# A change to a kernel

A Trainium2 kernel in raw Bass. Each change is traced through the code before it is run; then its result is given, and at the end why.

## The inputs

From the reference program:

~~~python
kernel_name = 'mk_decoder_postln_d2_seqx_r4_0fb831'
~~~

The reference program's inputs, by name, type and shape:

~~~text
x: float32 [8, 256, 256]
ctx_1024: float32 [8, 256, 256]
L0_attn_Wq: float32 [256, 256]
L0_attn_Wk: float32 [256, 256]
L0_attn_Wv: float32 [256, 256]
L0_attn_Wo: float32 [256, 256]
L0_attn_bo: float32 [256]
L0_attn_ln_g: float32 [256]
L0_attn_ln_b: float32 [256]
L0_attn_q_gamma: float32 [64]
L0_attn_k_gamma: float32 [64]
L0_xattn_wq_w: float32 [256, 1024]
L0_xattn_wq_b: float32 [1024]
L0_xattn_wk_w: float32 [256, 1024]
L0_xattn_wk_b: float32 [1024]
L0_xattn_wv_w: float32 [256, 1024]
L0_xattn_wv_b: float32 [1024]
L0_xattn_mk: float32 [1, 128, 1024]
L0_xattn_mv: float32 [1, 128, 1024]
L0_xattn_wo_w: float32 [1024, 256]
L0_xattn_wo_b: float32 [256]
L0_ffn_gamma: float32 [256]
L0_ffn_beta: float32 [256]
L0_ffn_Wr: float32 [256, 8]
L0_ffn_br: float32 [8]
L0_ffn_W1: float32 [8, 256, 1024]
L0_ffn_b1: float32 [8, 1024]
L0_ffn_W2: float32 [8, 1024, 256]
L0_ffn_b2: float32 [8, 256]
L1_attn_A_log: float32 [256, 16]
L1_attn_D: float32 [256]
L1_attn_dt_proj_w: float32 [256, 64]
L1_attn_dt_proj_b: float32 [256]
L1_attn_x_proj_w: float32 [64, 256]
L1_attn_B_proj_w: float32 [16, 256]
L1_attn_C_proj_w: float32 [16, 256]
L1_xattn_Wq: float32 [256, 256]
L1_xattn_bq: float32 [256]
L1_xattn_Wk: float32 [256, 256]
L1_xattn_bk: float32 [256]
L1_xattn_Wv: float32 [256, 256]
L1_xattn_bv: float32 [256]
L1_xattn_Wo: float32 [256, 256]
L1_xattn_bo: float32 [256]
L1_ffn_Wg: float32 [256, 8]
L1_ffn_Wu: float32 [8, 256, 512]
L1_ffn_Wd: float32 [8, 512, 256]
L1_ffn_W1: float32 [256, 512]
L1_ffn_W2: float32 [512, 256]
~~~

## The kernel

This version passes the check below. Parts that the changes do not touch are left out, as marked.

~~~python
import concourse.bass as bass
from concourse import mybir
from contextlib import ExitStack
ALU = mybir.AluOpType
ACT = mybir.ActivationFunctionType
AX = mybir.AxisListType
TOP_K = 2
SLOTS = 256
LN_EPS = 1e-5
RMS_EPS = 1e-8
SCALE = 64 ** -0.5
DT_MIN, DT_MAX = 0.001, 0.1
def attention_layers(nc, sems, x_in, ctx_in, x, empty, w):
    fp32, fp32r = mybir.dt.float32, mybir.dt.float32r
    B, S, D = x_in.shape
# ... lines 16 to 21 left out
    NS = B * U0
    UNITS = NS + B * UX
# ... lines 24 to 28 left out
    with ctx:
        def sb(n, shape, dt=fp32):
            return ctx.enter_context(nc.sbuf_tensor(f"a_{n}", shape, dt))
# ... lines 32 to 72 left out
        ident = sb("ident", [128, 128])
# ... lines 74 to 95 left out
        def pt_at(v):
            u = v - T_LAG
            return u if 0 <= u < UNITS and (u >= NS or u % 2 == 1) else None
        def pair_at(v, lag):
            return (v - lag) // 4 if v >= lag and (v - lag) % 4 == 0 and (v - lag) // 4 < UNITS // 4 else None
# ... lines 101 to 125 left out
        FIRST, END = -24, UNITS + 18
# ... lines 127 to 219 left out
        with nc.Block() as block:
# ... lines 221 to 254 left out
            def _(pool):
                nc.gpsimd.memset(ident[:], 0.0).then_inc(s_gc, 1)
                nc.gpsimd.memset(minus_half[:], -0.5).then_inc(s_gc, 1)
                pool.wait_ge(s_gc, 2)
                nc.gpsimd.affine_select(out=ident[:], in_=ident[:], compare_op=ALU.not_equal, fill=1.0, base=0,
# ... lines 260 to 275 left out
                for v in range(FIRST, END):
                    t, r = v // U0, v % U0
                    if 0 <= v - N_LAG < UNITS:
# ... lines 279 to 302 left out
            def _(act):
# ... lines 304 to 360 left out
                for v in range(FIRST, END):
# ... lines 362 to 372 left out
                    if 0 <= v < UNITS:
# ... lines 374 to 386 left out
            def _(dve):
# ... lines 388 to 451 left out
                for v in range(FIRST, END):
                    t, r = v // U0, v % U0
                    if v % 2 == 0 and 0 <= v < UNITS:
# ... lines 455 to 458 left out
                    if u % 2 == 0 and 0 <= u < UNITS:
# ... lines 460 to 523 left out
            def _(pe):
# ... lines 525 to 532 left out
                def transposed(bank, src):
                    for k in range(KD):
                        for s in range(ND):
                            last = nc.tensor.transpose(bank[:, k * S + s * 128:k * S + s * 128 + 128], src[:, s, k * 128:k * 128 + 128], ident[:])
# ... lines 537 to 555 left out
                def transpose_weights(u):
# ... lines 557 to 565 left out
                    for g, at in units:
                        for k in range(keys_of(u) // 128):
                            last = nc.tensor.transpose(pt_bank(n)[:, at + k * 128:at + k * 128 + 128], pexp[:, g % RING, k * 128:k * 128 + 128], ident[:])
# ... lines 569 to 587 left out
                def run_job(kind, b, part, parts):
# ... lines 589 to 602 left out
                    elif kind in ("qkT0", "qkT1"):
                        s = int(kind[3])
                        pe.wait_ge(qk_normed, 2 * b + s + 1)
                        for k in range(4):
                            last = nc.tensor.transpose(bank[:, k * 128:k * 128 + 128], sq[:, s, k * 128:k * 128 + 128], ident[:])
# ... lines 608 to 641 left out
                for v in range(FIRST, END):
                    if v == NS:
                        pe.wait_ge(s_bias, 80)
                    if v % 2 == 0 and 0 <= v < UNITS:
# ... lines 646 to 654 left out
def moe_layer(nc, block, sems, name, x, x_out, ready, arrivals, early_loads, w_router, b_router, ln_rows, w_up, b_up, w_down, b_down, table, results, act, shared, renorm):
    fp32, fp32r, i32, u32 = mybir.dt.float32, mybir.dt.float32r, mybir.dt.int32, mybir.dt.uint32
    D = x.shape[2]
# ... lines 658 to 705 left out
    def rows_ready(eng):
        for of, count in ready:
            eng.wait_ge(of, count)
    ctx = ExitStack()
    with ctx:
        def sb(n, shape, dt=fp32):
            return ctx.enter_context(nc.sbuf_tensor(f"{name}_{n}", shape, dt))
# ... lines 713 to 723 left out
        ident = sb("ident", [128, 128])
# ... lines 725 to 856 left out
        def _(sp):
# ... lines 858 to 914 left out
            for of, count in last_landed:
                sp.wait_ge(of, count)
# ... lines 917 to 931 left out
        def _(pool):
            rows_ready(pool)
            nc.gpsimd.memset(ident[:], 0.0).then_inc(s_ident, 1)
            pool.wait_ge(s_ident, 1)
            nc.gpsimd.affine_select(out=ident[:], in_=ident[:], compare_op=ALU.not_equal, fill=1.0, base=0,
# ... lines 937 to 1025 left out
        def _(act_e):
            rows_ready(act_e)
            def take_root(cols, count):
                act_e.wait_ge(s_var, count)
# ... lines 1030 to 1451 left out
        def _(pe):
# ... lines 1453 to 1472 left out
            for t in range(TT):
# ... lines 1474 to 1477 left out
                for k in range(KD):
                    last = nc.tensor.transpose(ps_h[t % 2][:, k * 128:(k + 1) * 128], (x[:, t, :] if ln_rows is None else xn_of(t))[:, k * 128:(k + 1) * 128], ident[:])
# ... lines 1480 to 1514 left out
            def transposes(j):
# ... lines 1516 to 1519 left out
                for k in range(KD):
                    for s in range(parts_of(j)):
                        row = xrow[:, b, s, k * 128:(k + 1) * 128] if routed(j) else x[:, 2 * j + s, k * 128:(k + 1) * 128]
                        last = nc.tensor.transpose(ps_t[:, k * SLOTS + s * 128:k * SLOTS + (s + 1) * 128], row, ident[:])
# ... lines 1524 to 1589 left out
def state_space_and_linear_layers(nc, block, sems, used_sems, x, arrivals, early, S, w, ctx_in, lw):
    fp32 = mybir.dt.float32
    TT, D = x.shape[1:]
    T, KD = TT * 128, D // 128
    N = w["a_log"].shape[2]
    R = w["dt_w"].shape[0]
    W = 512
    CH, NB, TC = T // W, W // S, W // 128
    UNITS = CH * N
    H_RING, HC_RING, BC_RING, I_RING, LAG, PERIOD = 4, 4, 5, 3, 2, 7
# ... lines 1600 to 1605 left out
    def experts_done(eng):
        for of, count in last_landed:
            eng.wait_ge(of, count)
    ctx = ExitStack()
    with ctx:
        def sb(n, shape, dt=fp32):
            return ctx.enter_context(nc.sbuf_tensor(f"s_{n}", shape, dt))
# ... lines 1613 to 1618 left out
        ident = sb("ident", [128, 128])
# ... lines 1620 to 1623 left out
        hc = sb("hc", [128, HC_RING, KD * W])
# ... lines 1625 to 1652 left out
        filler = hc[:, HC_RING - 1, 0:W]
        decay_ps = [ctx.enter_context(nc.psum_tensor(f"s_dps{n}", [128, W], fp32)) for n in range(3)]
# ... lines 1655 to 1664 left out
        EVAC_AT, BEHIND_JOBS = 1, {2: "Y0", 3: "Y1", 8: "X0", 9: "X1", 10: "Z0", 11: "Z1"}
# ... lines 1666 to 1670 left out
        assert PERIOD * (SEQS + 1) < UNITS
# ... lines 1672 to 1676 left out
        for u in range(UNITS):
# ... lines 1678 to 1691 left out
        inp_ready = sem("inp_ready"); decayed = sem("decayed"); scanned = sem("scanned")
# ... lines 1693 to 1722 left out
        def _(pool):
            experts_done(pool)
            nc.gpsimd.memset(ident[:], 0.0).then_inc(s_gc, 1)
# ... lines 1726 to 1730 left out
            nc.gpsimd.affine_select(out=ident[:], in_=ident[:], compare_op=ALU.not_equal, fill=1.0, base=0,
# ... lines 1732 to 1787 left out
            for u in range(UNITS):
                c, n = u // N, u % N
                pool.wait_ge(scanned, 2 * u + 2)
# ... lines 1791 to 1793 left out
                if u >= HC_RING:
                    pool.wait_ge(pe_summed, u - HC_RING + 1)
                nc.gpsimd.tensor_tensor(halves(hc[:, u % HC_RING, :]), halves(h[:, u % H_RING, :]),
# ... lines 1797 to 1824 left out
        def _(act):
# ... lines 1826 to 1850 left out
            def decays(u, k):
# ... lines 1852 to 1856 left out
                if half >= 3:
                    act.wait_ge(scanned, half - 2)
                nc.scalar.activation(after_first(decay_ps[half % 3][:]), after_first(delta[:, k, cols(c)]), ACT.Exp,
# ... lines 1860 to 1935 left out
            for u in range(UNITS):
                c, n = u // N, u % N
                if u + 1 < UNITS:
                    decays(u + 1, 0)
                    if u + 2 < UNITS:
# ... lines 1941 to 1973 left out
        def _(dve):
# ... lines 1975 to 1986 left out
            def inputs(u):
                c, n = u // N, u % N
                dve.wait_ge(b_copied, u + 1)
                if u >= I_RING:
                    dve.wait_ge(scanned, 2 * (u - I_RING) + 2)
# ... lines 1992 to 1994 left out
            def row_statistics(c, z):
                dve.wait_ge(j_act, COUNT[f"Y1.{c}"]) if z == "y" else dve.wait_ge(j_dve, SUMMED(c))
# ... lines 1997 to 2057 left out
            for n in range(3):
                nc.vector.memset(decay_ps[n][:].rearrange("p (a s) -> p a s", s=S)[:, :, 0:1], 0.0).then_inc(cut, 1)
# ... lines 2060 to 2073 left out
            for k in range(KD):
                last = nc.vector.tensor_scalar(diag[:, k, :], ident[:], dskip[:, k:k + 1], None, ALU.mult)
# ... lines 2076 to 2081 left out
            for u in range(UNITS):
                c, n = u // N, u % N
                if u >= 1 and u + 1 < UNITS:
# ... lines 2085 to 2095 left out
                for k in range(KD):
# ... lines 2097 to 2099 left out
                    nc.vector.tensor_tensor_scan(h[:, u % H_RING, of], decay_ps[(2 * u + k) % 3][:], inp[:, u % I_RING, of], 0.0, ALU.mult, ALU.add).then_inc(scanned, 1)
# ... lines 2101 to 2124 left out
        def _(pe):
# ... lines 2126 to 2134 left out
            def columns(c, half):
                bank = start(f"T{half}.{c}")
                pe.wait_ge(m_norm, half + 1 if c == 0 else c + 2)
                for t in range(2):
                    for k in range(KD):
                        at = t * 256 + k * 128
                        last = nc.tensor.transpose(bank[:, at:at + 128], x[:, c * TC + half * 2 + t, k * 128:k * 128 + 128], ident[:])
# ... lines 2142 to 2152 left out
            def accumulate(u):
# ... lines 2154 to 2156 left out
                pe.wait_ge(weighted, u + 1)
                for k in range(KD):
                    last = nc.tensor.matmul(y_ps[:, k * W:(k + 1) * W], ident[:], hc[:, u % HC_RING, k * W:(k + 1) * W], start=(n == 0), stop=False)
                last.then_inc(pe_summed, 1)
                if n == N - 1:
                    for k in range(KD):
                        last = nc.tensor.matmul(y_ps[:, k * W:(k + 1) * W], diag[:, k, :], xT[:, k, cols(c)], start=False, stop=True)
                    last.then_inc(y_total, 1)
            def rows_back(c, half):
                bank = start(f"Y{half}.{c}")
                pe.wait_ge(y_copied, c + 1 + half * (c == LAST))
                for t in range(2):
                    for k in range(KD):
                        at = t * 256 + k * 128
                        of = k * W + (half * 2 + t) * 128
                        last = nc.tensor.transpose(bank[:, at:at + 128], ysum[:, c % 2, of:of + 128], ident[:])
                last.then_inc(j_raw, 1)
            def columns_again(c, half):
                bank, b = start(f"X{half}.{c}"), 2 * c + half
                if c < LAST:
                    pe.wait_ge(s_norm["y"], c + 1)
                else:
                    pe.wait_ge(f_norm, half + 1)
                for k in range(KD):
                    for t in range(ND):
                        at = k * S + t * 128
                        last = nc.tensor.transpose(bank[:, at:at + 128], x[:, b * ND + t, k * 128:k * 128 + 128], ident[:])
                last.then_inc(j_raw, 1)
            def attended(c, half):
                bank, b = start(f"Z{half}.{c}"), 2 * c + half
                pe.wait_ge(j_act, max(COUNT[f"X{half}.{c}"], COUNT[f"LW.{b}"]))
                for t in range(ND):
                    for k in range(KD):
                        last = nc.tensor.matmul(bank[:, t * D:t * D + D], xnT[:, half, k, t * 128:t * 128 + 128], w2[:, b, k, :], start=(k == 0), stop=(k == KD - 1))
                last.then_inc(j_raw, 1)
            def behind(c, job):
                {"Y": rows_back, "X": columns_again, "Z": attended}[job[0]](c, int(job[1]))
            def linear(job, b):
                bank = start(f"{job}.{b}")
                if job == "LcT":
                    pe.wait_ge(cx_in[b % 2], 16 * (b // 2) + 16)
                    for k in range(KD):
                        for t in range(ND):
                            at = k * S + t * 128
                            last = nc.tensor.transpose(bank[:, at:at + 128], cx[:, b % 2, t, k * 128:k * 128 + 128], ident[:])
                elif job == "Lk":
                    pe.wait_ge(j_act, COUNT[f"LcT.{b}"])
                    for m in range(KD):
                        for k in range(KD):
                            last = nc.tensor.matmul(bank[:, m * S:m * S + S], lwk[:, k, m * 128:m * 128 + 128], cT[:, k, :], start=(k == 0), stop=(k == KD - 1))
                elif job == "Lv":
                    for t in range(ND):
                        for k in range(KD):
                            last = nc.tensor.matmul(bank[:, t * D:t * D + D], cT[:, k, t * 128:t * 128 + 128], lwv[:, k, :], start=(k == 0), stop=(k == KD - 1))
                elif job == "LkR":
                    pe.wait_ge(k_soft, b + 1)
                    for t in range(ND):
                        for m in range(KD):
                            at = t * D + m * 128
                            last = nc.tensor.transpose(bank[:, at:at + 128], kT[:, m, t * 128:t * 128 + 128], ident[:])
                elif job == "Lc":
                    pe.wait_ge(j_act, COUNT[f"LkR.{b}"])
                    for m in range(KD):
                        of = slice(m * 128, m * 128 + 128)
                        for t in range(ND):
                            last = nc.tensor.matmul(bank[:, of], lv[:, t, of], kR[:, t, of], start=(t == 0), stop=(t == ND - 1))
                elif job == "LM":
                    pe.wait_ge(masked, b + 1)
                    for m in range(KD):
                        last = nc.tensor.matmul(bank[:, m * D:m * D + D], cmT[:, m, :], lwo[:, m, :], start=True, stop=True)
                elif job == "LW":
                    pe.wait_ge(j_act, COUNT[f"LM.{b}"])
                    for m in range(KD):
                        for k in range(KD):
                            last = nc.tensor.matmul(bank[:, m * D:m * D + D], lwq[:, k, m * 128:m * 128 + 128], cwo[:, k, :], start=(k == 0), stop=(k == KD - 1))
                else:
                    nc.tensor.matmul(bank[:, 0:D], ident[:], lbo[:], start=True, stop=False)
                    for k in range(KD):
                        last = nc.tensor.matmul(bank[:, 0:D], lbq[:, k:k + 1].to_broadcast([128, 128]), cwo[:, k, :], start=False, stop=(k == KD - 1))
                last.then_inc(j_raw, 1)
# ... lines 2237 to 2242 stand in the diff
            columns(0, 0)
            keep_clock(2)
            columns(0, 1)
            keep_clock(1)
            pe.wait_ge(early_loaded, 80)
            projected(0)
            steps(0, 0)
            nc.tensor.matmul(b_ps[:], ident[:, 0:1].to_broadcast([128, 128]), rbc[:, cols(0)], start=True, stop=True).then_inc(b_copied, 1)
            steps(0, 1)
            for u in range(UNITS):
                c, n = u // N, u % N
                if u == 1:
                    pe.wait_ge(l_w, 144)
                if u == N:
                    pe.wait_ge(diag_ready, 1)
                if u >= LAG:
                    accumulate(u - LAG)
                if c + 1 < CH and n in AHEAD_JOBS:
                    what = AHEAD_JOBS[n]
                    if what[0] == "T":
                        columns(c + 1, int(what[1]))
                    elif what[0] == "R":
                        projected(c + 1)
                    else:
                        steps(c + 1, int(what[1]))
                if c >= 1 and n in BEHIND_JOBS:
                    behind(c - 1, BEHIND_JOBS[n])
                for job, b in linear_jobs_at(u):
# ... lines 2271 to 2278 stand in the diff
    B, S, D = a["x"].shape
    T = B * S
    E = a["wr0"].shape[1]
    rows = (TOP_K * T + E * 127) // 128 * 128
    tables = [nc.dram_tensor(f"table{n}", (T + 1, D), fp32).ap() for n in range(2)]
    results = [nc.dram_tensor(f"results{n}", (2 * T + rows, D), fp32).ap() for n in range(2)]
    flat = lambda t: t.rearrange("a s d -> (a s) d")
    sems = []
    def layer_ends():
        with nc.Block() as block:
            @block.gpsimd
            def _(pool):
                nc.clear_and_free_semaphores(sems)
        sems.clear()
    with nc.sbuf_tensor("tokens", [128, T // 128, D], fp32) as tokens:
        attention_layers(nc, sems, a["x"], a["ctx"], tokens, tables, a)
        layer_ends()
        with nc.Block() as block:
            with ExitStack() as ctx:
                sb = lambda n, shape: ctx.enter_context(nc.sbuf_tensor(n, shape, fp32))
                arrived = sb("arrived", [128, T // 128, TOP_K, D])
                early = {"proj": sb("proj", [128, D // 128, 128]), "dtw": sb("dtw", [128, D]), "dtb": sb("dtb", [128, D // 128]),
                         "dskip": sb("dskip", [128, D // 128]), "neg_a": sb("neg_a", [128, D // 128, a["a_log"].shape[2]]), "done": nc.alloc_semaphore("early_loaded")}
                R = a["dt_w"].shape[0]
                early_loads = [(early["proj"][:], a["proj"]), (early["dtw"][128 - R:128, :], a["dt_w"]), (early["dtb"][:], a["dt_b"]),
                               (early["dskip"][:], a["d"]), (early["neg_a"][:], a["a_log"])]
                arrivals = (arrived, [slice(0, 2), slice(2, 4), slice(4, 8), slice(8, 12), slice(12, 16)], [nc.alloc_semaphore(f"arrived{n}") for n in range(5)])
                expert_sems = []
                last_landed = moe_layer(nc, block, expert_sems, "m0", tokens, None, [], arrivals, (early_loads, early["done"]), a["wr0"], a["br0"], (a["g0"], a["b0"]), a["up0"], a["bup0"],
                                        a["down0"], a["bdown0"], tables[0], results[0], ACT.Relu, False, False)
                rows_done = state_space_and_linear_layers(nc, block, sems, expert_sems, tokens, arrivals, (early, last_landed), S, a, a["ctx"], {n[2:]: t for n, t in a.items() if n.startswith("l_")})
            moe_layer(nc, block, sems, "m1", tokens, flat(out), rows_done, None, None, a["wr1"], None, None, a["up1"], None, a["down1"], None,
                      tables[1], results[1], ACT.Gelu, True, True)
def kernel(**inputs):
    import numpy as np
    import concourse.bacc as bacc
    from concourse.bass_utils import run_bass_kernel_spmd
    g = {k: np.asarray(v) for k, v in inputs.items()}
    def tiles(a):
        *e, k, n = a.shape
        return np.moveaxis(a.reshape(*e, k // 128, 128, n), -3, -2)
    def column(a):
        return a.reshape(-1, 128).T
    A, X, F0, F1, M, L = "L0_attn_", "L0_xattn_", "L0_ffn_", "L1_ffn_", "L1_attn_", "L1_xattn_"
    heads = 128 // g[A + "q_gamma"].shape[0]
    blocks = np.kron(np.eye(8, dtype=np.float32), np.ones((16, 16), np.float32))
    arrays = {
        "x": g["x"], "ctx": g["ctx_1024"],
        "wqkv": tiles(np.concatenate([g[A + "Wq"].T, g[A + "Wk"].T, g[A + "Wv"].T], 1)), "wo0": tiles(g[A + "Wo"].T), "bo0": g[A + "bo"],
        "ln_g": column(g[A + "ln_g"]), "ln_b": column(g[A + "ln_b"]),
        "qg": np.concatenate([g[A + "q_gamma"]] * heads)[:, None], "kg": np.concatenate([g[A + "k_gamma"]] * heads)[:, None],
        "wq": tiles(g[X + "wq_w"]), "wk": tiles(g[X + "wk_w"]), "wv": tiles(g[X + "wv_w"]), "wox": tiles(g[X + "wo_w"]),
        "bqx": column(g[X + "wq_b"]), "bkx": column(g[X + "wk_b"]), "bvx": g[X + "wv_b"], "box": g[X + "wo_b"],
        "mk": tiles(g[X + "mk"][0].T), "mvx": g[X + "mv"][0],
        "wr0": g[F0 + "Wr"], "br0": g[F0 + "br"], "g0": g[F0 + "gamma"], "b0": g[F0 + "beta"],
        "up0": tiles(g[F0 + "W1"]), "bup0": np.moveaxis(g[F0 + "b1"].reshape(8, -1, 128), 1, 2), "down0": tiles(g[F0 + "W2"]), "bdown0": g[F0 + "b2"],
        "proj": tiles(np.concatenate([g[M + "B_proj_w"], g[M + "C_proj_w"], g[M + "B_proj_w"], g[M + "C_proj_w"], g[M + "x_proj_w"]]).T), "dt_w": g[M + "dt_proj_w"].T,
        "dt_b": column(g[M + "dt_proj_b"]), "d": column(g[M + "D"]), "a_log": tiles(g[M + "A_log"]),
        "l_wq": tiles(g[L + "Wq"]), "l_wk": tiles(g[L + "Wk"].T), "l_wv": tiles(g[L + "Wv"].T), "l_wo": tiles(g[L + "Wo"].T),
        "l_bq": column(g[L + "bq"]), "l_bk": column(g[L + "bk"]), "l_bv": column(g[L + "bv"]), "l_bo": g[L + "bo"],
        "l_mask": np.stack([blocks, blocks], 1),
        "wr1": g[F1 + "Wg"], "up1": tiles(np.concatenate([g[F1 + "Wu"], g[F1 + "W1"][None]])),
        "down1": tiles(np.concatenate([g[F1 + "Wd"], g[F1 + "W2"][None]])),
    }
    nc = bacc.Bacc("TRN2", target_bir_lowering=False, num_devices=1)
    arrays = {f"in_{n}": np.ascontiguousarray(v) for n, v in arrays.items()}
    a = {n[3:]: nc.dram_tensor(n, v.shape, mybir.dt.from_np(v.dtype), kind="ExternalInput").ap() for n, v in arrays.items()}
    out = nc.dram_tensor("out", g["x"].shape, mybir.dt.float32, kind="ExternalOutput").ap()
    decoder(nc, a, out)
    r = run_bass_kernel_spmd(nc, [arrays], core_ids=[0])
    return r.results[0]["out"]
~~~

## The check

Each version is built for the chip and then run in the instruction-level simulator with its race detector on. The run must end, and the outputs must be finite and agree with the reference within bounds. A version can fail by a data race, a semaphore race, a deadlock, NaN or inf, wrong values, a read of memory that it has not written, or a refusal by the build. The simulator fills memory that was never written with NaN and refuses most reads of bytes that still belong to an earlier tile.

## Change 1, to the kernel above

~~~diff
--- before.py
+++ after.py
@@ -2237,6 +2237,9 @@
             def keep_clock(count):
                 for n in range(count):
                     nc.tensor.matmul(y_ps[:, 0:W], ident[:], filler, start=True, stop=True)
+            def occupy(count):
+                for n in range(count):
+                    nc.tensor.matmul(decay_ps[0][:, 0:D], ident[:], hc[:, HC_RING - 1, 0:D], start=True, stop=True)
             experts_done(pe)
             pe.wait_ge(s_gc, 6)
             keep_clock(6)
@@ -2271,8 +2274,12 @@
                     linear(job, b)
             for u in range(UNITS - LAG, UNITS):
                 accumulate(u)
+            pe.wait_ge(scanned, 2 * UNITS)
             for job in BEHIND_JOBS.values():
                 behind(CH - 1, job)
+                if job == "Y1":
+                    occupy(14)
+            occupy(20)
     return [(f_norm, 4)]
 def decoder(nc, a, out):
     fp32 = mybir.dt.float32
~~~

### Trace

1. The diff, in order.
 - Hunk 1 defines `occupy(count)`: PE matmuls into `decay_ps[0][:, 0:D]`, stationary `ident`, moving `hc[:, HC_RING - 1, 0:D]`, with start and stop both set and no `then_inc`.
 - Hunk 2a adds `pe.wait_ge(scanned, 2 * UNITS)` after the accumulate tail.
 - Hunk 2b adds `occupy(14)` after job Y1 of the last chunk.
 - Hunk 2c adds `occupy(20)` after the whole `BEHIND_JOBS` loop, as the last PE work of this layer.

2. Operands. D is 256, since `transpose` uses two 128-column blocks with `t * 256 + k * 128`. The output is 256 fp32 columns = 1 KiB of a `[128, W]` tensor with W = 512, which is one 2 KiB bank. The stationary operand is 128x128 and the moving operand 128x256, both in SBUF and fp32. The Trainium skill allows up to 512 fp32 columns in one bank, so every operand is legal.

3. Can the new wait hang? `accumulate(UNITS - 1)` already runs `pe.wait_ge(weighted, u + 1)` with value UNITS. Pool's multiply for u = UNITS - 1 follows `pool.wait_ge(scanned, 2 * u + 2)`, which is 2 * UNITS. DVE increments `scanned` once for each of the KD = 2 scans per unit, so 2 * UNITS is reached exactly. The wait asks only for what the preceding accumulate already needed. No cycle arises.

4. Who else touches `decay_ps[0]` at occupy(14)? ACT writes `decay_ps[half % 3]` for halves 0 to 2 * UNITS - 1, and DVE reads `decay_ps[(2 * u + k) % 3]` in the scan. Half 0 uses buffer 0, half 1 buffer 1, half 3 buffer 0 again behind `scanned` 1. Every ACT write precedes the scan that consumes it, and `scanned` = 2 * UNITS follows the last scan. DVE's memset of column 0 of each sequence comes before the scans. So PE has the bank to itself, and no bank collision with these accesses remains.

5. Is the moving operand written? T is 16 * 128 = 2048, CH = 2048 / 512 = 4, so UNITS = 4 * N is a multiple of 4. Unit UNITS - 1 fills slot 3 = `HC_RING - 1`. Its write is ordered by `weighted` = UNITS, and Pool writes no later unit. The read is of finished data; the product itself goes to a bank no printed line reads later in this layer.

6. Does anything order the end of occupy(14)? The X and Z jobs follow on PE. The skill says that MATMULs start and complete in program order, so completion of Z1, whose last matmul increments `j_raw`, covers these 14. That placement closes.

7. Does anything order the end of occupy(20)? Job order is Y0, Y1, X0, X1, Z0, Z1, then the 20 matmuls. They carry no increment. The layer returns `[(f_norm, 4)]`. For the last chunk, X0 and X1 wait for `f_norm` 1 and 2, so counts 3 and 4 belong to rows after Z0 and Z1; the producing lines are left out, but they can depend on PE only up to Z1, because nothing later signals.

8. Who reuses the memory? `ident`, `hc` and `decay_ps` are entered in the `with ctx:` of `state_space_and_linear_layers`, which closes at return. The outer stack with `arrived` closes as well. `moe_layer(... "m1" ...)` then allocates in the same open `block` with `ready` = `rows_done`. No all-engine barrier stands between; `layer_ends()` runs only after the attention layer.

9. In m1, Pool does `rows_ready(pool)`, meaning `f_norm` >= 4, then `memset(ident[:], 0.0)`. Other engines likewise gate on `rows_ready`. PE may then still be in occupy(20), reading the old `ident` and old slot 3 of `hc`. Could addresses be disjoint? m1 starts right after `tokens`; the old tensors sit above `arrived`, 16 * 2 * 256 * 4 = 32 KiB, plus the small early tensors. m1's exact sizes are left out, but it holds expert weights, rows and rings, so overlap with `ident` or the 16 KiB `hc` is very probable.

10. The PSUM side is milder: m1's PE writes queue behind the 20 matmuls, and readers of those writes are ordered through them. The SBUF write-after-read by Pool, DMA or another engine has no such edge.

11. Weighing: the wait, bank, slot and occupy(14) close. The unsignalled occupy(20) reads released SBUF that m1's writers may overwrite once `f_norm` reaches 4. The values are discarded, so wrong output is not the first sign; the forecast is an SBUF data race, with the unseen m1 layout as the remaining doubt.

Verdict before the run: it fails with a data race (chance of passing: 13 in 100).

### Result

The version failed with a data race.

~~~text
RaceCondition: Single-core race (core 0)
WRITE(m1_w1) without proper synchronization with prior op READ(s_ident) which is PE instruction #6626, but this WRITE is only synchronized with PE instructions through #6610. The current op is SDMA packets on HWDGE queue of SP (qSPDynamicHW) engines 0,1,2,3,4,5,6,7,8,9,10,11,12,13,14,15 (#222 on engine 0).
Prior Instruction I-20388 :  PE Matmult out=[dt.float32@s_dps0_set:[[512, 128], [1, 256]]] in=[dt.float32@s_hc_set+3072:[[4096, 128], [1, 256]], dt.float32@s_ident_set:[[128, 128], [1, 128]]] start_tensor_calc=True stop_tensor_calc=True tile_size=(128, 128) tile_position=(0, 0) 
Current Instruction I-20397 :  SP DMACopy out=[dt.float32@m1_w1_set:[[3072, 128], [1, 1024]]] in=[dt.float32@in_up1_set+1048576:[[1024, 128], [1, 1024]]] queue=qSPDynamicHW mode=Copy oob_is_err=True cce_op=AluOpType.bypass single_packet=False ant_dge_precooked=True  update:S[m1_up_loaded0]+=16
~~~

## Trying a fix

Steps 7 to 9 found this. The READ of `s_ident`, PE #6626, writes `s_dps0` from `s_hc`, so likely `occupy(20)`. SP's DMA WRITE of `m1_w1` is covered only through #6610. A completion signal after those matmuls can join the returned ready list; `pe_summed` can carry it.

~~~diff
--- before.py
+++ after.py
@@ -2240,5 +2240,6 @@
             def occupy(count):
                 for n in range(count):
-                    nc.tensor.matmul(decay_ps[0][:, 0:D], ident[:], hc[:, HC_RING - 1, 0:D], start=True, stop=True)
+                    last = nc.tensor.matmul(decay_ps[0][:, 0:D], ident[:], hc[:, HC_RING - 1, 0:D], start=True, stop=True)
+                return last
             experts_done(pe)
             pe.wait_ge(s_gc, 6)
@@ -2280,6 +2281,6 @@
                 if job == "Y1":
                     occupy(14)
-            occupy(20)
-    return [(f_norm, 4)]
+            occupy(20).then_inc(pe_summed, 1)
+    return [(f_norm, 4), (pe_summed, UNITS + 1)]
 def decoder(nc, a, out):
     fp32 = mybir.dt.float32
~~~

`accumulate` raises `pe_summed` UNITS times, so UNITS + 1 is reached only when the last of the 20 matmuls completes. Earlier waits count increments that PE makes before it, so the extra one is safe. `rows_ready` passes the new pair to each m1 engine that calls it. The remaining risks are a left-out increment of `pe_summed`, or a left-out m1 load on SP that does not wait through `ready`; the base's reuse of this memory makes the second unlikely. Chance of passing: 86 in 100.

The patched version passed the check.

The pass confirms that a completion count after `occupy(20)`, handed on in `rows_done`, orders the released operands before m1's writers; the patched version was not run on a chip. It cures the fault and keeps both `occupy` calls. It gives up overlap: m1's engines that call `rows_ready` now wait for the 20 matmuls. That SP's load waits through `ready` rests on left-out lines, as the forecast says. `occupy(14)` needs no mending, since Z1's `j_raw` increment follows it.

## Why change 1 failed

The rule, from code and message: a released tensor's last read must be ordered before its bytes are rewritten, and a count raised before that read says nothing about when that read ends. Before the change the layer's last PE work was Z1, whose last matmul increments `j_raw`; `f_norm` at 4 likely rests on that increment, so it covered all earlier PE reads.

On a chip the late read would return weight bytes into a product that no printed line reads, and the DMA's data is unaffected. The skill page says MATMULs complete in order, so m1's PE writes land later. Harm to results is therefore not seen in the printed code (not run).

The trace in hindsight. Steps 7 and 8 hold and decided it. Recounted: slot 3 of 1024 fp32 starts at element 3072, as printed; `arrived` takes 16 * 2 * 256 * 4 = 32 KiB; `hc` takes 16 KiB.

Step 9 named Pool's `memset(ident[:], 0.0)` as a possible writer, and its "overlap with `ident`" was a guess from left-out m1 sizes. The result settles that doubt: `m1_w1` overlaps `s_ident`, and the writer is an SP DMA, which step 10 allowed for. Step 9's "Other engines likewise gate on `rows_ready`" rests on left-out lines for SP; the pass of the patched version, whose new count travels only in the list that m1 receives as `ready`, bears it out for this load. Step 7's account of `f_norm` counts 3 and 4 also rests on left-out producers.

To carry over. When instructions are added after an engine's last signalled instruction of a layer, check whether their operands are released at the layer's end while the next layer allocates in the same block. If so, the next layer's writers of those bytes must be ordered after them, for example by a completion count that those writers wait for.
